# A change to a kernel

A Trainium2 kernel in raw Bass. Each change is traced through the code before it is run; then its result is given, and at the end why.

## The inputs

From the reference program:

~~~python
kernel_name = 'mk_seq_preln_d1_jaxref_r8_549cf1'
_drawn_inputs = setup_inputs
def setup_inputs(seed: int=0):
    np.random.seed(seed)
    _w = jnp.asarray
    def _L0_attn_setup():
        import jax, jax.numpy as jnp
        import numpy as np
        EPS = 1e-05
        HEADS = 16
        DIM_HEAD = 64
        SCALE = DIM_HEAD ** (-0.5)
        def _layernorm(x, g, b):
            mu = jnp.mean(x, axis=-1, keepdims=True)
            var = jnp.var(x, axis=-1, keepdims=True)
            return (x - mu) * jax.lax.rsqrt(var + EPS) * g + b
        key = jax.random.key(seed)
        ks = jax.random.split(key, 4)
        b, n, dim = (2, 256, 128)
        inner = HEADS * DIM_HEAD
        x = jax.random.normal(ks[0], (b, n, dim), dtype=jnp.float32)
        Wq = jax.random.normal(ks[1], (dim, inner), dtype=jnp.float32) * dim ** (-0.5)
        Wkv = jax.random.normal(ks[2], (dim, 2 * DIM_HEAD), dtype=jnp.float32) * dim ** (-0.5)
        Wo = jax.random.normal(ks[3], (inner, dim), dtype=jnp.float32) * inner ** (-0.5)
        return {'x': x, 'ln1_g': jnp.ones((dim,), jnp.float32), 'ln1_b': jnp.zeros((dim,), jnp.float32), 'Wq': Wq, 'Wkv': Wkv, 'Wo': Wo, 'ln2_g': jnp.ones((dim,), jnp.float32), 'ln2_b': jnp.zeros((dim,), jnp.float32)}
    _L0_attn_in = _L0_attn_setup()
    def _L0_ffn_setup():
        import jax, jax.numpy as jnp
        import numpy as np
        H = 128
        F = 512
        E = 8
        TOP_K = 2
        B, S = (1, 256)
        key = jax.random.key(seed)
        k0, k1, k2, k3 = jax.random.split(key, 4)
        hidden_states = jax.random.normal(k0, (B, S, H), dtype=jnp.float32)
        gate_w = jax.random.normal(k1, (E, H), dtype=jnp.float32) * 0.02
        gate_up_w = jax.random.normal(k2, (E, 2 * F, H), dtype=jnp.float32) * 0.02
        down_w = jax.random.normal(k3, (E, H, F), dtype=jnp.float32) * 0.02
        return {'hidden_states': hidden_states, 'gate_w': gate_w, 'gate_up_w': gate_up_w, 'down_w': down_w}
    _L0_ffn_in = _L0_ffn_setup()
    _d = {'L0_attn_x': _L0_attn_in['x'], 'L0_attn_ln1_g': _L0_attn_in['ln1_g'], 'L0_attn_ln1_b': _L0_attn_in['ln1_b'], 'L0_attn_Wq': _L0_attn_in['Wq'], 'L0_attn_Wkv': _L0_attn_in['Wkv'], 'L0_attn_Wo': _L0_attn_in['Wo'], 'L0_attn_ln2_g': _L0_attn_in['ln2_g'], 'L0_attn_ln2_b': _L0_attn_in['ln2_b'], 'L0_ffn_gate_w': _L0_ffn_in['gate_w'], 'L0_ffn_gate_up_w': _L0_ffn_in['gate_up_w'], 'L0_ffn_down_w': _L0_ffn_in['down_w']}
    _x0 = _d['L0_attn_x']
    _d['L0_attn_x'] = jax.random.normal(jax.random.fold_in(jax.random.key(seed), 1), (4, 512, 128), dtype=_x0.dtype)
    del _x0
    return _d
def setup_inputs(seed=0):
    import zlib
    import numpy as np
    out = dict(_drawn_inputs(seed))
    spreads = {'L0_attn_ln1_g': (1.0, 0.2),
     'L0_attn_ln1_b': (0.0, 0.1),
     'L0_attn_ln2_g': (1.0, 0.2),
     'L0_attn_ln2_b': (0.0, 0.1)}
    factors = {'L0_ffn_gate_w': 8.0, 'L0_ffn_gate_up_w': 8.0, 'L0_ffn_down_w': 8.0}
    for name, (base, spread) in spreads.items():
        noise = np.random.default_rng([zlib.crc32(name.encode()), seed]).standard_normal(out[name].shape)
        drawn = base * np.exp(spread * noise) if base else spread * noise
        out[name] = jnp.asarray(drawn.astype(out[name].dtype))
    for name, factor in factors.items():
        out[name] = (out[name] * factor).astype(out[name].dtype)
    return out
~~~

## The kernel

This version passes the check below. Parts that the changes do not touch are left out, as marked.

~~~python
from contextlib import ExitStack
import concourse.bass as bass
from concourse import mybir
F32 = mybir.dt.float32
F32R = mybir.dt.float32r
U32 = mybir.dt.uint32
ALU = mybir.AluOpType
ACT = mybir.ActivationFunctionType
AX_X = mybir.AxisListType.X
P = 128
HEADS = 16
DH = 64
EPS = 1e-5
UH = 8
UP = UH // 2
JT = 4
TOP_K = 2
Q_SLOTS = 10
SUM_SLOTS = 6
RAW_SLOTS = 5
SPREAD = 32
LOW_ROW = 32
def attention_schedule(units):
    slots, lead = UH * JT, MAX_LEAD
    placed = []
    def place(slot, order, kind, u, a):
        placed.append((slot, order, (kind, u, a)))
    for n, kind in enumerate(IN_STEPS):
        place(FIRST_V_AT if kind in ("V", "VC") else -1000 + n, 4, kind, 0, 0)
        for b in range(1, units // 2):
            place(2 * slots * (b - 1) + IN_AT[n] + (LATER if b == 1 else 0), 4, kind, b, 0)
    for b in range(units // 2 - 1):
        at, lag = (AFTER_AT, 2) if b < units // 2 - 2 else (LATE_AFTER_AT, 0.25)
        for n, kind in enumerate(AFTER_STEPS):
            place(2 * slots * (b + 1) + at[n], 4, kind, b, 0)
        for n in range(TOP_K * JT if b < units // 2 - 2 else EARLY_SENDS):
            place(2 * slots * (b + 1) + at[AFTER_STEPS.index("PLACE")] + lag * n, 4.5, "SEND", b, n)
    for pair in range(units * UP):
        u, p = divmod(pair, UP)
        at = (-30, -11, *FIRST_Q_AT)[pair] if pair < 4 else 8 * pair - 19 - lead
        place(at, 3, "Q", u, p)
        place(at + 1, 3, "QHI", u, p)
        place(-8 if pair == 1 else at + 1, 4, "QLO", u, p)
        for jt in range(JT):
            place(8 * pair + PV_AT[jt], 2, "PV", u, p * JT + jt)
        place(8 * pair + PV_AT[-1] + 1, 1, "RAW", u, p)
    for n in range(units * slots):
        u, a = divmod(n, slots)
        place(n, 0, "EXP", u, a)
        place(n - 15 if n < 12 else (n - 12) // 2 if n < 32 else n - 16 - lead, 1, "MAX", u, a)
    for n, (head, _) in enumerate(shifts(units)):
        place(FIRST_SHIFT_AT[n] if n < 2 else JT * head - lead + 1, 3, "SHIFT", n, 0)
    for u in range(units):
        after = slots * (u + 1)
        if u < units - 1:
            place(after + SUM_AT[0], 5, "SUM", u, 0)
            place(after + SUM_AT[1], 5, "SUM", u, 1)
            for n, kind in enumerate(RECIP_STEPS):
                place(after + RECIP_AT[n], 5, kind, u, 0)
            for c in range(UP):
                place(after + NORM_AT[c], 5, "NORM", u, c)
                place(after + NORM_AT[c] + OUT_LAG, 5, "OUT", u, c)
        else:
            for c, at in enumerate(LAST_SUM_AT):
                place(after + at, 6, "SUM", u, c)
            for n, (kind, a) in enumerate(LAST_STEPS):
                place(after + LAST_SUM_AT[1] + 1, 9 + n, kind, u, a)
    return [step for _, _, step in sorted(placed, key=lambda entry: entry[:2])]
MAX_LEAD = 6
IN_STEPS = ("STAT0", "APPLY0", "XT", "XL", "K", "KL", "V", "VC")
IN_AT = (5, 14, 18, 18, 21, 22, 25, 26)
AFTER_AT = (29, 30, 33, 45, 51, 52, 54, 54, 55, 57, 58, 60, 61, 63, 65, 67, 69, 84, 88, 92, 95)
LATE_AFTER_AT = (29, 30, 33, 40, 45, 47, 48, 48, 49, 50, 52, 53, 54, 54.5, 55, 55, 56, 58, 59, 60, 61)
PV_AT = (6, 8, 9, 11)
NORM_AT = (14, 17, 19, 22)
OUT_LAG = 5
RECIP_STEPS = ("SUMS", "SPREAD", "RECIP", "GATHER")
RECIP_AT = (6, 6, 9, 9)
SUM_AT = (-7, 5)
LAST_SUM_AT = (-7, 4)
LAST_STEPS = (("SUMS", 0), ("SPREAD", 0), ("RECIP", 0), ("GATHER", 0), ("NORM", 0), ("NORM", 1), ("OUT", 0),
              ("NORM", 2), ("OUT", 1), ("NORM", 3), ("OUT", 2), ("OUT", 3))
FIRST_Q_AT = (-3, 3)
FIRST_SHIFT_AT = (-7.5, 2)
FIRST_V_AT = 5
LATER = 8
VECTOR_HEADS = (7,)
WQ_PAIRS = (0, 1, 2, 4, 8)
BUSY = {"start": 20, "K": 8, "MAX": 5, "V": 3, "rows": 1}
def shifts(units):
    return [(0, 2), (2, 2)] + [(head, 4) for head in range(4, units * UH, 4)]
EXPERTS = 8
SLOT = P
ROW = P + 2
NOWHERE = 1 << 20
LIST_TILES = (9, 8)
FIRST_TILES = sum(LIST_TILES)
RAW_TILES = 6
EARLY_ROWS = 2
OPEN = 3
EARLY_SENDS = 0
AFTER_STEPS = ("YT", "YSTAT", "YADD", "XSTAT", "XNORM", "X3T", "LOGIT", "CHOOSE0", "CHOOSE1", "CHOOSE2",
               "CHOOSE3", "CHOOSE4", "CHOOSE5", "CHOOSE6", "CHOOSE7", "RANK", "PLACE", "LIST0", "LIST1", "LIST2", "LIST3")
def kernel_body(nc, x, ln1_g, ln1_b, wq, wkv, wo, ln2_g, ln2_b, gate_wT, gate_upT, downT,
                              eye, head_rows, sum_rows, low_parts, lower, out):
    NB, S, D = x.shape
    T = NB * S
    TPB = S // P
    E = gate_wT.shape[1]
    F = gate_upT.shape[2] // 2
    FC = F // P
    UNITS = NB * HEADS // UH
    PAIRS = HEADS // 2
    SCALE = float(DH) ** -0.5
    assert D == P and S == 4 * P and JT == TPB and UNITS == 2 * NB
    x_t = x.rearrange("b (p t) d -> b p t d", t=TPB)
    out_t = out.rearrange("b (p t) d -> b p t d", t=TPB)
    sorted_rows = nc.dram_tensor("sorted_rows", [(E + 1) * T, ROW], F32).ap()
    parts = nc.dram_tensor("parts", [TOP_K * T, P], F32).ap()
    NT = (TOP_K * T + E * (SLOT - 1)) // SLOT
    REST = NT - FIRST_TILES
    JS = T // SLOT
    for count, batches in ((LIST_TILES[0], NB - 2), (FIRST_TILES, NB - 1)):
        assert count * SLOT < TOP_K * batches * S - E * (SLOT - 1) + SLOT
    LB = NB - 1
    FILLS = (E + 1) * T // S
    steps = attention_schedule(UNITS)
    shift_heads = shifts(UNITS)
    first_heads = [head for head, _ in shift_heads]
    last_unit = UNITS - 1
    with ExitStack() as whole:
        def sb(stack, name, shape, dt=F32):
            return stack.enter_context(nc.sbuf_tensor(name, shape, dt))
        def ps(stack, name, shape):
            return stack.enter_context(nc.psum_tensor(name, shape, F32))
        def sem(name):
            return whole.enter_context(nc.semaphore(name))
        ident = sb(whole, "ident", [P, P])
        minus_half = sb(whole, "minus_half", [P, TPB])
        stats = sb(whole, "stats", [P, TPB, 6])
        moments = sb(whole, "moments", [P, TPB, 2])
        var_eps = sb(whole, "var_eps", [P, TPB])
        rstd = sb(whole, "rstd", [P, TPB])
        neg_mean = sb(whole, "neg_mean", [P, TPB])
        offset = sb(whole, "offset", [P, TPB])
        x1 = sb(whole, "x1", [P, NB * TPB, P])
        yT = sb(whole, "yT", [P, S])
        z = sb(whole, "z", [P, TPB, P])
        x3 = sb(whole, "x3", [P, TPB, P])
        x3T = yT
        xr = sb(whole, "xr", [P, TOP_K, TPB, ROW])
        ids = sb(whole, "ids", [P, NB, TOP_K, TPB], U32)
        before = sb(whole, "before", [P, P])
        ones = sb(whole, "ones", [P, P])
        bases = sb(whole, "bases", [P, E])
        steps_of = sb(whole, "steps_of", [P, E, JS])
        places = sb(whole, "places", [P, REST])
        g2 = sb(whole, "g2", [P, P])
        b2 = sb(whole, "b2", [P, P])
        gw = sb(whole, "gw", [P, E])
        tri = sb(whole, "tri", [P, E, E])
        most = sb(whole, "most", [P, TPB])
        over = sb(whole, "over", [P, TPB])
        pr = sb(whole, "pr", [P, TPB, E])
        cmp = sb(whole, "cmp", [P, TPB, E, E])
        eqs = sb(whole, "eqs", [P, TPB, E, E])
        cnt = sb(whole, "cnt", [P, TPB, E])
        picked = sb(whole, "picked", [P, TPB, E])
        pick = sb(whole, "pick", [P, TOP_K, TPB, E])
        upto = sb(whole, "upto", [P, TPB + 1, E])
        rank = sb(whole, "rank", [P, TPB, E])
        of_pick = sb(whole, "of_pick", [P, TOP_K, TPB, E])
        share = sb(whole, "share", [P, TOP_K, TPB])
        place_f = sb(whole, "place_f", [P, TOP_K, TPB])
        place_i = sb(whole, "place_i", [P, TOP_K, TPB], U32)
        more = sb(whole, "more", [P, E])
        more_upto = sb(whole, "more_upto", [P, E])
        begun = sb(whole, "begun", [P, E + 1])
        turned_from = sb(whole, "turned_from", [P, E])
        taken = sb(whole, "taken", [P, E])
        passed = sb(whole, "passed", [P, REST, E])
        tile_e = sb(whole, "tile_e", [P, REST])
        tile_j = sb(whole, "tile_j", [P, REST])
        tile_at = sb(whole, "tile_at", [P, 2, NT], U32)
        steps_more = sb(whole, "steps_more", [P, E, JS])
        raw_w = sb(whole, "raw_w", [P, E * 2 * F])
        xs_early = sb(whole, "xs_early", [P, EARLY_ROWS, ROW])
        psums = sb(whole, "psums", [P, SUM_SLOTS, S])
        sumsel = sb(whole, "sumsel", [P, 3, 32])
        headsel = sb(whole, "headsel", [P, UP, P], F32R)
        sums = sb(whole, "sums", [P, S])
        spread = sb(whole, "spread", [P, SPREAD])
        rinv = sb(whole, "rinv", [P, SPREAD])
        halves = sb(whole, "halves", [P, 2, SPREAD], F32R)
        rhl = sb(whole, "rhl", [P, S], F32R)
        raw = sb(whole, "raw", [P, RAW_SLOTS, S])
        ao = sb(whole, "ao", [P, 2, S])
        wof = sb(whole, "wof", [P, PAIRS, P])
        q_ps = ps(whole, "q_ps", [P, S])
        pv_ps = ps(whole, "pv_ps", [P, S])
        sum_ps = ps(whole, "sum_ps", [P, S])
        y_ps = ps(whole, "y_ps", [P, S])
        assert (NB - 1) % 2 == 1 and E == EXPERTS and S % SLOT == 0
        half_set = sem("half_set")
        idle_set = sem("idle_set")
        x1_in = [sem(f"x1_in{b}") for b in range(NB)]
        consts_in = sem("consts_in")
        consts2_in = sem("consts2_in")
        ln_stats = sem("ln_stats")
        ln_rstd = sem("ln_rstd")
        dve_own = sem("dve_own")
        pool_own = sem("pool_own")
        y_ready = sem("y_ready")
        xn_ready = sem("xn_ready")
        y_turned = sem("y_turned")
        z_ready = sem("z_ready")
        y_normed = sem("y_normed")
        y_added = sem("y_added")
        x1_offset = sem("x1_offset")
        x3_ready = sem("x3_ready")
        x3_turned = sem("x3_turned")
        x3T_ready = sem("x3T_ready")
        logit_mm = sem("logit_mm")
        logit_less = sem("logit_less")
        prob_exp = sem("prob_exp")
        consts_set = sem("consts_set")
        x3_copied = sem("x3_copied")
        rows_filled = sem("rows_filled")
        picked_ready = sem("picked_ready")
        rank_mm = sem("rank_mm")
        rank_read = sem("rank_read")
        place_ready = sem("place_ready")
        rows_sent = sem("rows_sent")
        tiles_ready = sem("tiles_ready")
        w_in = [sem(f"w_in{e}") for e in range(E)]
        down_mm = sem("down_mm")
        xs_in = [sem(f"xs_in{k}") for k in range(FIRST_TILES)] + [sem(f"xs_pair{n}") for n in range((REST + 1) // 2)]
        def tile_in(k):
            return k if k < FIRST_TILES else FIRST_TILES + (k - FIRST_TILES) // 2
        def tiles_with(k):
            return sum(tile_in(n) == tile_in(k) for n in range(NT))
        count = {"dve": 0, "pool": 0, "ln": 0, "ln_pool": 0, "ln_dve": 0}
        def link(dve, ins):
            ins.then_inc(dve_own, 1)
            count["dve"] += 1
            dve.wait_ge(dve_own, count["dve"])
        def link_pool(pool, ins):
            ins.then_inc(pool_own, 1)
            count["pool"] += 1
            pool.wait_ge(pool_own, count["pool"])
        norm_of = {"STAT0": xn_ready, "YSTAT": y_normed, "XSTAT": x3_ready}
        applied = [(norm_of[kind], b + 2 if kind == "STAT0" else b + 1) for kind, b, _ in
                   [*steps, *((kind, LB, 0) for kind in AFTER_STEPS)] if kind in norm_of]
        def ln_moments(dve, tile):
            if count["ln_dve"]:
                dve.wait_ge(ln_rstd, count["ln_dve"])
            count["ln_dve"] += 1
            for t in range(TPB):
                last = nc.vector.bn_stats(stats[:, t, :], tile[:, t, :])
            link(dve, last)
            for t in range(TPB):
                last = nc.vector.bn_aggr(moments[:, t, :], stats[:, t, :])
            last.then_inc(ln_stats, 1)
        def ln_rsqrt(pool, twice=False):
            scale, add = (1.0 + EPS, EPS * EPS) if twice else (1.0, EPS)
            count["ln_pool"] += 1
            pool.wait_ge(ln_stats, count["ln_pool"])
            if count["ln_pool"] >= 2:
                pool.wait_ge(*applied[count["ln_pool"] - 2])
            nc.gpsimd.tensor_scalar(neg_mean[:, :], moments[:, :, 0], -1.0, 1.0, ALU.mult, ALU.mult)
            link_pool(pool, nc.gpsimd.tensor_scalar(var_eps[:, :], moments[:, :, 1], scale, add, ALU.mult, ALU.add))
            link_pool(pool, nc.gpsimd.tensor_tensor(rstd[:, :], var_eps[:, :], minus_half[:, :], ALU.pow))
            nc.gpsimd.tensor_tensor(offset[:, :], neg_mean[:, :], rstd[:, :], ALU.mult).then_inc(ln_rstd, 1)
        def ln_apply(act, dst, src, tiles=range(TPB)):
            count["ln"] += 1
            act.wait_ge(ln_rstd, count["ln"])
            for t in tiles:
                last = nc.scalar.activation(dst[:, t, :], src[:, t, :], ACT.Identity, bias=offset[:, t:t + 1],
                                            scale=rstd[:, t:t + 1])
            return last
        def after_bank_read(kind, b):
            return {"YT": (z_ready, b + 1), "X3T": (x3T_ready, b + 1), "LOGIT": (logit_less, b + 1),
                    "RANK": (rank_read, b + 1)}[kind]
# ... lines 284 to 337 left out
        def add_offset(pool, b):
            tiles = x1[:, b * TPB:(b + 1) * TPB, :]
            pool.wait_ge(xn_ready, b + 2)
            pool.wait_ge(consts2_in, 64)
            nc.gpsimd.tensor_tensor(tiles, tiles, b2[:, :].unsqueeze(1).broadcast_to([P, TPB, P]),
                                    ALU.add).then_inc(x1_offset, 1)
# ... lines 344 to 366 left out
        def send_rows(i):
            n, t = divmod(i, TPB)
            nc.gpsimd.indirect_dma_start(
                out=sorted_rows, out_offset=bass.IndirectOffsetOnAxis(ap=place_i[:, n, t:t + 1], axis=0),
                in_=xr[:, n, t, :], in_offset=None, bounds_check=E * T - 1,
                oob_is_err=False).then_inc(rows_sent, 16)
        def last_norms(dve, kind, tiles, bank):
            def moments_of(tile):
                for t in range(TPB):
                    last = nc.vector.bn_stats(stats[:, t, :], tile[:, t, :])
                link(dve, last)
                for t in range(TPB):
                    last = nc.vector.bn_aggr(moments[:, t, :], stats[:, t, :])
                link(dve, last)
                nc.vector.tensor_scalar(var_eps[:, :], moments[:, :, 1], EPS, None, ALU.add).then_inc(ln_stats, 1)
                count["ln_dve"] += 1
                link(dve, nc.vector.tensor_scalar(neg_mean[:, :], moments[:, :, 0], -1.0, None, ALU.mult))
# ... lines 384 to 491 left out
        def list_tiles(dve, kind, n):
# ... lines 493 to 525 left out
            if kind == "LIST3":
# ... lines 527 to 530 left out
                link(dve, nc.vector.tensor_scalar(tile_e[:, 0:count], tile_e[:, 0:count], float(E - 1), None, ALU.min))
                at = slice(first, first + count)
                nc.vector.tensor_copy(tile_at[:, 0, at], tile_e[:, 0:count])
                nc.vector.tensor_copy(tile_at[:, 1, at], tile_j[:, 0:count]).then_inc(tiles_ready, 1)
        tile_expert = []
        def load_expert(pe, k):
            tile_expert.append(pe.value_load(tile_at[0:1, 0, k:k + 1], min_val=0, max_val=E - 1))
        def load_gate_up(sp, e):
            sp.dma_start(raw_w[:, e * 2 * F:(e + 1) * 2 * F], gate_upT[e]).then_inc(w_in[e], 16)
        def load_rows(sp, k, dst):
            at = sp.value_load(tile_at[0:1, 1, k:k + 1], min_val=0, max_val=(E + 1) * T - SLOT)
            sp.dma_start(dst, sorted_rows[bass.ds(at, SLOT), :]).then_inc(xs_in[tile_in(k)], 16)
        names = """wkv_in wq_in wo_in ones_set wkv_split wq_split headsel_set
            x_turned xnT_sb xh_ready xl_ready k_mm kh_ready kl_ready v_mm v_ready
# ... lines 545 to 552 left out
        def vector_sums(head):
            return head // UH == last_unit and head % UH in VECTOR_HEADS
# ... lines 555 to 557 left out
        def sums_done(eng, heads):
            eng.wait_ge(head_sum, sum(h < heads for h in gpsimd_heads))
            if any(h < heads for h in vector_heads):
                eng.wait_ge(vec_sum, sum(h < heads for h in vector_heads))
        def tail_vector(dve, kind, u, a):
            if kind == "RECIP":
# ... lines 564 to 568 left out
                nc.vector.tensor_tensor(halves[:, 1, :], rinv[:, :], halves[:, 0, :].bitcast(F32),
                                        ALU.subtract).then_inc(recip_done, 1)
            if kind == "NORM":
                k = u * UP + a
                dve.wait_ge(norm_mm, k + 1)
# ... lines 574 to 615 left out
        def tail_tensor(pe, kind, u, a):
            b = u // 2
            if kind == "SUM":
                k = 2 * u + a
                sums_done(pe, 4 * (k + 1))
# ... lines 621 to 627 left out
                last.then_inc(sum_mm, 1)
            if kind == "NORM":
                k = u * UP + a
                pe.wait_ge(rhl_in, 32 * (u + 1))
# ... lines 632 to 635 left out
            if kind == "OUT":
# ... lines 637 to 643 left out
                nc.tensor.matmul(y_ps[:, :], wof[:, c, :], ao[:, k % 2, :], start=c == 0,
                                 stop=c == PAIRS - 1).then_inc(out_mm, 1)
        last_pv = max(n for n, step in enumerate(steps) if step[0] == "PV")
        tail_steps = [step for step in steps[last_pv:] if step[0] in ("RAW", *RECIP_STEPS, "NORM", "OUT")]
        assert all(step in tail_steps or step[0] in ("PV", "SUM") for step in steps[last_pv:])
        steps = [step for step in steps if step not in tail_steps]
        with ExitStack() as att:
# ... lines 651 to 681 left out
            def rows_came(eng, n):
                eng.wait_ge(mrow_in[n % 2], 16 * sum(heads // 2 for _, heads in shift_heads[n % 2:n + 1:2]))
            def k_bank(b):
                return pv_ps if b == 0 else q_ps
# ... lines 686 to 738 left out
                def split(raw_ap, high, low, done):
                    link_pool(pool, nc.gpsimd.tensor_scalar(high, raw_ap, 1.0, 1.0, ALU.mult, ALU.mult))
                    nc.gpsimd.tensor_tensor(low, raw_ap, high.bitcast(F32), ALU.subtract).then_inc(done, 1)
# ... lines 742 to 808 left out
            def _(dve):
                nc.vector.memset(kly[DH:DH + 1, :, :].bitcast(F32), 1.0).then_inc(ones_set, 1)
                link(dve, nc.vector.memset(less_max[:, :, :].bitcast(F32), 0.0))
                for kind, u, a in steps:
# ... lines 813 to 835 left out
                    if kind == "KL":
                        dve.wait_ge(kh_ready, b + 1)
                        nc.vector.tensor_tensor(kly[0:DH, b % 2, :], k_bank(b)[0:DH, :],
                                                khh[0:DH, b % 2, :].bitcast(F32),
                                                ALU.subtract).then_inc(kl_ready, 1)
                    if kind == "QLO":
                        for hd in range(2):
                            h = 2 * (u * UP + a) + hd
# ... lines 844 to 886 left out
            def _(act):
                for kind, u, a in steps:
# ... lines 889 to 902 left out
                    if kind == "VC":
                        act.wait_ge(v_mm, b + 1)
                        nc.scalar.activation(v[:, b % 2, :, :], q_ps[:, 0:TPB * DH].rearrange("p (t d) -> p t d", d=DH),
                                             ACT.Copy).then_inc(v_ready, 1)
                    if kind == "QHI":
                        k = u * UP + a
                        act.wait_ge(q_mm, k + 1)
# ... lines 910 to 934 left out
            def _(pe):
                def product(dst, wh, wl, mh, ml, start, stop):
                    nc.tensor.matmul(dst, wh, mh, start=start, stop=False, skip_group_check=True)
                    nc.tensor.matmul(dst, wl, mh, start=False, stop=False, skip_group_check=True)
                    return nc.tensor.matmul(dst, wh, ml, start=False, stop=stop, skip_group_check=True)
                def bank_read(kind, u, a):
                    if kind in AFTER_STEPS:
                        return after_bank_read(kind, u)
                    return {"XT": (xnT_sb, u + 1), "K": (kl_ready, u + 1), "V": (v_ready, u + 1),
                            "Q": (q_lo, 2 * (u * UP + a + 1))}[kind]
                def keep_busy(times):
                    for _ in range(times):
                        nc.tensor.matmul(y_ps[:, :], idle_rows[:, 0:P], idle_rows, start=True, stop=True)
# ... lines 948 to 951 left out
                for kind, u, a in steps:
# ... lines 953 to 1017 left out
                    if kind == "PV":
                        pair, jt = divmod(a, JT)
                        k = u * UP + pair
                        pe.wait_ge(exp_done, k * 2 * JT + JT + jt + 1)
                        if a == 0:
# ... lines 1023 to 1030 left out
                        if jt == JT - 1:
                            last.then_inc(pv_mm, 1)
                    if (kind, u, a) == ("SUM", last_unit, 1):
                        pe.wait_ge(tiles_ready, 1)
                        for k in range(OPEN):
# ... lines 1036 to 1039 left out
        with ExitStack() as moe:
            GU, DN = 2 * F, FC * P
# ... lines 1042 to 1044 left out
            EOW = 16
# ... lines 1046 to 1062 left out
            def rows(k):
                if k < EARLY_ROWS:
                    return xs_early[:, k, :]
                return xs_first[:, k - EARLY_ROWS, :] if k < FIRST_TILES else xs_rest[:, k - FIRST_TILES, :]
# ... lines 1067 to 1072 left out
            BETWEEN = {"YT": 3, "YSTAT": 3, "YADD": 4, "XSTAT": 4, "XNORM": 5, "X3T": 6, "LOGIT": 6, "CHOOSE0": 6, "CHOOSE1": 7,
# ... lines 1074 to 1076 left out
            SEND_AT = 9
            ROW_SENDS = range(SEND_AT, SEND_AT + TOP_K * TPB * 2 // 3 + 1)
            assert SEND_AT >= BETWEEN["PLACE"] and EOW >= TOP_K * TPB + 4
            BEHIND = ("LOGIT",)
            def between(k):
                return [kind for kind in AFTER_STEPS if BETWEEN[kind] == k]
            def results_due(k):
                due = 0
                for turn in range(3, k + 1):
                    step = 1
                    if turn in ROW_SENDS:
                        step = 0
                    elif turn >= ROW_SENDS.stop:
                        step = 1 + (turn - ROW_SENDS.stop) % 2
                    due = min(due + step, turn - 2, NT)
                return due
            VECTOR_LOW = 3
            def low_gate_up(eng, e, done):
                eng.wait_ge(wh_ready, e + 1)
                cols = slice(e * GU, (e + 1) * GU)
                eng.tensor_tensor(wl[:, cols], raw_w[:, cols], wh[:, cols].bitcast(F32), ALU.subtract).then_inc(done, 1)
            def low_gate_up_pieces(pool, e):
                pool.wait_ge(wh_ready, e + 1)
                for n in range(2):
                    cols = slice(e * GU + n * F, e * GU + (n + 1) * F)
                    nc.gpsimd.tensor_tensor(wl[:, cols], raw_w[:, cols], wh[:, cols].bitcast(F32),
                                            ALU.subtract).then_inc(wl_pool, 1)
                    pool.wait_ge(wl_pool, 2 * (e - VECTOR_LOW) + n + 1)
            def sent(eng, k):
                eng.wait_ge(parts_sent[k % EOW], 16 * (k // EOW + 1))
# ... lines 1107 to 1109 left out
                def load_down(e):
                    sp.dma_start(wd[:, e * DN:(e + 1) * DN].rearrange("p (c n) -> p c n", n=P),
                                 downT[e].rearrange("(c p) n -> p c n", p=P)).then_inc(wd_in, 16)
# ... lines 1113 to 1138 left out
                def send(k):
                    pool.wait_ge(eow_ready, k + 1)
                    nc.gpsimd.indirect_dma_start(
                        out=parts, out_offset=bass.IndirectOffsetOnAxis(ap=rows(k)[:, P + 1:P + 2].bitcast(U32), axis=0),
                        in_=eow[:, k % EOW, :], in_offset=None, bounds_check=TOP_K * T - 1,
                        oob_is_err=False).then_inc(parts_sent[k % EOW], 16)
# ... lines 1145 to 1159 left out
            def _(dve):
                def x_low(k):
                    dve.wait_ge(xeh_ready, k + 1)
                    if k >= 2:
                        dve.wait_ge(up_mm, k - 1)
                    nc.vector.tensor_tensor(xel[:, k % 2, :], xt_ps[:, :], xeh[:, k % 2, :].bitcast(F32),
                                            ALU.subtract).then_inc(xel_ready, 1)
                def hidden(k):
                    dve.wait_ge(gelu_done, k + 1)
                    dve.wait_ge(up_mm, k + 1)
                    if k >= 2:
                        dve.wait_ge(ht_mm, k - 1)
                    nc.vector.tensor_tensor(ha[:, k % 2, :], up_ps[:, k % 2, :], gl[:, k % 2, :],
                                            ALU.mult).then_inc(ha_ready, 1)
                def weigh(k):
                    dve.wait_ge(down_mm, k + 1)
                    if k >= EOW:
                        sent(dve, k - EOW)
                    nc.vector.tensor_scalar(eow[:, k % EOW, :], down_ps[:, :], rows(k)[:, P:P + 1], None,
                                            ALU.mult).then_inc(eow_ready, 1)
# ... lines 1180 to 1182 left out
                low_gate_up(dve, 1, wl_ready)
                tail_vector(dve, "NORM", last_unit, 0)
                low_gate_up(dve, 2, wl_ready)
                tail_vector(dve, "NORM", last_unit, 1)
                hidden(1)
                tail_vector(dve, "NORM", last_unit, 2)
                tail_vector(dve, "NORM", last_unit, 3)
                hidden(2)
                for k in range(OPEN, NT + 3):
# ... lines 1192 to 1205 left out
                def high_weights(e):
                    gate_up = slice(e * GU, (e + 1) * GU)
                    act.wait_ge(w_in[e], 16)
                    nc.scalar.activation(wh[:, gate_up], raw_w[:, gate_up], ACT.Copy).then_inc(wh_ready, 1)
                def x_high(k):
                    act.wait_ge(xt_mm, k + 1)
                    if k >= 2:
                        act.wait_ge(up_mm, k - 1)
                    nc.scalar.activation((xe if k < RAW_TILES else xeh)[:, k % 2, :], xt_ps[:, :],
                                         ACT.Copy).then_inc(xeh_ready, 1)
                def gelu(k):
                    act.wait_ge(gate_mm, k + 1)
                    if k >= 2:
                        act.wait_ge(ha_ready, k - 1)
                    nc.scalar.activation(gl[:, k % 2, :], gate_ps[:, k % 2, :], ACT.Gelu).then_inc(gelu_done, 1)
                def take_turned(k):
                    act.wait_ge(ht_mm, k + 1)
                    if k >= 2:
                        act.wait_ge(down_mm, k - 1)
                    nc.scalar.activation(ht[:, k % 2, :], ht_ps[:, :], ACT.Copy).then_inc(ht_ready, 1)
# ... lines 1226 to 1255 left out
            def _(pe):
                def turn_in(k):
                    if k == 0:
                        pe.wait_ge(raw_ready, UNITS * UP)
                    elif k <= RAW_TILES:
                        pe.wait_ge(xeh_ready, k)
                    else:
                        pe.wait_ge(xel_ready, k - RAW_TILES)
                    pe.wait_ge(xs_in[tile_in(k)], 16 * tiles_with(k))
                    nc.tensor.transpose(xt_ps[:, :], rows(k)[:, 0:P], ident[:, :]).then_inc(xt_mm, 1)
                def weights(k, of_each, first, width):
                    return bass.ds(tile_expert[k] * of_each + first, width)
                def times(dst, k, first):
                    cols = weights(k, GU, first, F)
                    if k < RAW_TILES:
                        return nc.tensor.matmul(dst, xe[:, k % 2, :], raw_w[:, cols], start=True, stop=True)
                    nc.tensor.matmul(dst, xeh[:, k % 2, :], wh[:, cols], start=True, stop=False)
                    nc.tensor.matmul(dst, xeh[:, k % 2, :], wl[:, cols], start=False, stop=False)
                    return nc.tensor.matmul(dst, xel[:, k % 2, :], wh[:, cols], start=False, stop=True)
                def turn_hidden(k):
                    pe.wait_ge(ha_ready, k + 1)
                    if k >= 1:
                        pe.wait_ge(ht_ready, k)
                    for c in range(FC):
                        part = slice(c * P, (c + 1) * P)
                        last = nc.tensor.transpose(ht_ps[:, part], ha[:, k % 2, part], ident[:, :])
                    last.then_inc(ht_mm, 1)
                def down(k):
                    pe.wait_ge(ht_ready, k + 1)
                    if k >= 1:
                        pe.wait_ge(eow_ready, k)
                    else:
                        pe.wait_ge(ao_ready, UNITS * UP)
                    for c in range(FC):
                        last = nc.tensor.matmul(down_ps[:, :], ht[:, k % 2, c * P:(c + 1) * P],
                                                wd[:, weights(k, DN, c * P, P)], start=c == 0, stop=c == FC - 1)
                    last.then_inc(down_mm, 1)
                def between_step(kind):
                    if kind in ("X3T", "LOGIT", "RANK"):
                        pe.wait_ge(*after_bank_read({"X3T": "YT", "LOGIT": "X3T", "RANK": "LOGIT"}[kind], LB))
                    after_tensor(pe, kind, LB, bank)
                def gate(k):
                    if k < RAW_TILES:
                        pe.wait_ge(xeh_ready, k + 1)
                    else:
                        pe.wait_ge(xel_ready, k + 1 - RAW_TILES)
                    if k >= 2:
                        pe.wait_ge(gelu_done, k - 1)
                    times(gate_ps[:, k % 2, :], k, 0).then_inc(gate_mm, 1)
                def up(k):
                    if k >= 2:
                        pe.wait_ge(ha_ready, k - 1)
                    times(up_ps[:, k % 2, :], k, F).then_inc(up_mm, 1)
                def keep_busy(times):
                    for _ in range(times):
                        nc.tensor.matmul(ht_ps[:, :], headsel[:, 0, :], headsel[:, :, :].rearrange("p k c -> p (k c)"),
                                         start=True, stop=True)
# ... lines 1313 to 1322 left out
                turn_in(2)
                tail_tensor(pe, "NORM", last_unit, 0)
                gate(2)
                tail_tensor(pe, "NORM", last_unit, 1)
                tail_tensor(pe, "OUT", last_unit, 0)
                tail_tensor(pe, "NORM", last_unit, 2)
                turn_hidden(0)
                tail_tensor(pe, "OUT", last_unit, 1)
                tail_tensor(pe, "NORM", last_unit, 3)
                up(2)
                tail_tensor(pe, "OUT", last_unit, 2)
# ... lines 1334 to 1376 left out
def kernel(**inputs):
# ... lines 1378 to 1381 left out
    def plain(name):
        return _np.ascontiguousarray(inputs[name])
    def turned(name, *axes):
        return _np.ascontiguousarray(_np.transpose(_np.asarray(inputs[name]), axes))
# ... lines 1386 to 1394 left out
    for name, a in data.items():
        arrays[f"in_{name}"] = a
        args.append(nc.dram_tensor(f"in_{name}", a.shape, _mybir.dt.from_np(a.dtype), kind="ExternalInput").ap())
    out = nc.dram_tensor("out_0", data["x"].shape, F32, kind="ExternalOutput").ap()
# ... lines 1399 to 1402 left out
~~~

## The check

Each version is built for the chip and then run in the instruction-level simulator with its race detector on. The run must end, and the outputs must be finite and agree with the reference within bounds. A version can fail by a data race, a semaphore race, a deadlock, NaN or inf, wrong values, a read of memory that it has not written, or a refusal by the build. The simulator fills memory that was never written with NaN and refuses most reads of bytes that still belong to an earlier tile. The race detector takes semaphore waits and drains, with what follows from them, as order. Queue order serves between TensorE's matmuls and transposes, except in the row-tile case below; on another engine it does not order a compute instruction's write after an earlier compute instruction's read, whatever the distance. It also counts as data races, when nothing orders them, two engines on one PSUM bank and 32-partition quadrant, reads included; two matmuls from different row tiles of one tiling mode into one bank and quadrant; and two Pool instructions in which different Q7 cores both read or both write the same 16 partitions, the cores being counted from each operand's start partition. A wait on an engine's compute instruction covers its earlier compute instructions. Most reads of SBUF or PSUM bytes last written under another tensor's name are refused, padding included.

## Change 1, to the kernel above

~~~diff
--- before.py
+++ after.py
@@ -37,10 +37,14 @@
             place(2 * slots * (b + 1) + at[AFTER_STEPS.index("PLACE")] + lag * n, 4.5, "SEND", b, n)
     for pair in range(units * UP):
         u, p = divmod(pair, UP)
-        at = (-30, -11, *FIRST_Q_AT)[pair] if pair < 4 else 8 * pair - 19 - lead
-        place(at, 3, "Q", u, p)
-        place(at + 1, 3, "QHI", u, p)
-        place(-8 if pair == 1 else at + 1, 4, "QLO", u, p)
+        if pair < 4:
+            at = (-30, -11, *FIRST_Q_AT)[pair]
+            place(at, 3, "Q", u, p)
+            place(at + 1, 3, "QHI", u, p)
+            place(-8 if pair == 1 else at + 1, 4, "QLO", u, p)
+        else:
+            for n, kind in enumerate(("Q", "QHI", "QLO")):
+                place(8 * pair - 25, 1.5 + 0.1 * n, kind, u, p)
         for jt in range(JT):
             place(8 * pair + PV_AT[jt], 2, "PV", u, p * JT + jt)
         place(8 * pair + PV_AT[-1] + 1, 1, "RAW", u, p)
@@ -53,12 +57,12 @@
     for u in range(units):
         after = slots * (u + 1)
         if u < units - 1:
-            place(after + SUM_AT[0], 5, "SUM", u, 0)
-            place(after + SUM_AT[1], 5, "SUM", u, 1)
+            place(after + SUM_AT[0], 2.5, "SUM", u, 0)
+            place(after + SUM_AT[1], 2.5, "SUM", u, 1)
             for n, kind in enumerate(RECIP_STEPS):
                 place(after + RECIP_AT[n], 5, kind, u, 0)
             for c in range(UP):
-                place(after + NORM_AT[c], 5, "NORM", u, c)
+                place(after + NORM_AT[c], 1.5, "NORM", u, c)
                 place(after + NORM_AT[c] + OUT_LAG, 5, "OUT", u, c)
         else:
             for c, at in enumerate(LAST_SUM_AT):
@@ -68,16 +72,16 @@
     return [step for _, _, step in sorted(placed, key=lambda entry: entry[:2])]
 MAX_LEAD = 6
 IN_STEPS = ("STAT0", "APPLY0", "XT", "XL", "K", "KL", "V", "VC")
-IN_AT = (5, 14, 18, 18, 21, 22, 25, 26)
+IN_AT = (5, 13, 17, 17, 21, 22, 25, 26)
 AFTER_AT = (29, 30, 33, 45, 51, 52, 54, 54, 55, 57, 58, 60, 61, 63, 65, 67, 69, 84, 88, 92, 95)
 LATE_AFTER_AT = (29, 30, 33, 40, 45, 47, 48, 48, 49, 50, 52, 53, 54, 54.5, 55, 55, 56, 58, 59, 60, 61)
-PV_AT = (6, 8, 9, 11)
-NORM_AT = (14, 17, 19, 22)
-OUT_LAG = 5
+PV_AT = (7, 7, 11, 11)
+NORM_AT = (15, 19, 21, 23)
+OUT_LAG = 4
 RECIP_STEPS = ("SUMS", "SPREAD", "RECIP", "GATHER")
-RECIP_AT = (6, 6, 9, 9)
-SUM_AT = (-7, 5)
-LAST_SUM_AT = (-7, 4)
+RECIP_AT = (8, 8, 10, 10)
+SUM_AT = (-5, 7)
+LAST_SUM_AT = (-5, 4)
 LAST_STEPS = (("SUMS", 0), ("SPREAD", 0), ("RECIP", 0), ("GATHER", 0), ("NORM", 0), ("NORM", 1), ("OUT", 0),
               ("NORM", 2), ("OUT", 1), ("NORM", 3), ("OUT", 2), ("OUT", 3))
 FIRST_Q_AT = (-3, 3)
~~~

### Trace

1. Hunks in diff order.
 - Pairs 4 and up place Q, QHI and QLO all at slot `8 * pair - 25`, orders 1.5, 1.6, 1.7 (q_ps, q_mm, q_lo).
 - Non-last SUM gets order 2.5 and NORM order 1.5 (psums, sum_ps, ao, norm_mm, out_mm).
 - IN_AT moves APPLY0 14 to 13, and XT and XL 18 to 17.
 - PV_AT becomes (7,7,11,11), NORM_AT (15,19,21,23), OUT_LAG 4, RECIP_AT (8,8,10,10), SUM_AT (-5,7), LAST_SUM_AT (-5,4).
 - No buffer, shape or instruction is added. Only the list that every engine walks is reordered.

2. Sizes: units = 8, slots = 32, UP = 4, 32 pairs, lead = 6. The old Q slot was `8 * pair - 19 - 6`, so Q keeps its slot (pair 4: 7, pair 16: 103, pair 31: 223). QHI and QLO come one slot sooner. MAX of pair p starts at 8p-22, still after QLO. Q_SLOTS = 10 means pair p reuses pair p-5, whose last EXP is at 8p-33, before 8p-25. This closes.

3. Is q_ps still handed over in list order? For b=2, XT is at 81, K at 85, KL at 86, Q at 87, V at 89, VC at 90, and the next Q at 95. The previous Q was at 79. For b=1, the extra 8 gives XT at 25, K at 29 and V at 33, with Q at 23, 31 and 39. Each user follows the previous reader's step. Late X3T sits at 192+47 = 239, while the last Q is at 223. `bank_read` names "Q": `2 * (u * UP + a + 1)` on q_lo, which matches two QLO pieces per pair.

4. PV waits `exp_done >= k * 2 * JT + JT + jt + 1`. At slot 8k+7, EXP 8k+7 has order 0 and precedes it, so jt=0 (8k+5) and jt=3 at 8k+11 (8k+8) are both met by earlier steps. RAW is at 8k+12 and the next pair's PV at 8k+15, so pv_ps alternates as before. The first PV at 7 follows V at 5.

5. The last-PV assertion: pair 31 gives its last PV at 259, order 2. RAW is at 260, SUM(7,1) at 260, and LAST_STEPS at 261. Unit 6's last OUT is at 224+27 = 251. Late AFTER ends at 253. Nothing else lands beyond 259, so the assert holds.

6. raw has 5 slots. NORM(u,0) at 32u+47 precedes RAW of pair 4u+5 at 32u+52. NORM(u,1) at 32u+51 precedes RAW 4u+6 at 32u+60. The later ones are looser.

7. psums has 6 slots. Head 8u+6 follows head 8u in the same slot. Its EXPs run 32u+24 to 32u+27, and SUM(u,0) is at 32u+27, order 2.5. Could Pool hold up the very SUM it waits for? That SUM needs heads below 8u+4, which precede it on Pool. The TensorE steps up to there shown in print do not need that head sum. The exponential buffer's depth is in left-out lines. SUM(u,1) at 32u+39 precedes the first EXP of head 8u+10 at 32u+40.

8. sum_ps: if SUM, NORM and SHIFT share a bank, their order matters. SHIFT falls at after+11 and after+27, order 3. SUM(u,1) is at +7, SUMS at +8, NORM at +15 to +23, and SUM(u+1,0) at +27, order 2.5. The old relative order was the same: SUM +5, SHIFT +11, NORM +14 to +22, SUM +25, SHIFT +27.

9. ao has two slots, so NORM k must follow OUT k-2. OUT is at +19, +23, +25, +27.
 - NORM 2 at +21 follows OUT 0 at +19.
 - NORM 3 at +23, order 1.5, now precedes OUT 1 at +23, order 5. In the old list both were at +22, order 5, with OUT 1 placed first.
 - A reuse wait would make VectorE pause at NORM 3 until TensorE reaches OUT 1.

10. What does TensorE do between those two? PV at +23 (8p+7) needs EXPs through +21 and, for pv_ps, RAW of the previous pair at +20. Both are earlier. OUT 1 needs ao_ready from NORM 1 at +19. Q at +23 was placed before NORM, so it goes first. QLO waits behind NORM 3 on VectorE, but the next q_ps user is at +25 or later, after OUT 1. No circle forms in an ordinary unit.

11. Unit 6 has NORM 3 and OUT 1 at 224+23 = 247. Late CHOOSE7 and RANK are at 192+55 = 247, order 4. TensorE's list is NORM 3, RANK, OUT 1. If RANK waits for a VectorE CHOOSE7 result, VectorE stands at NORM 3 waiting for OUT 1 behind RANK, which would be a circle. If the picks come from Pool or from CHOOSE6 at 246.5 or earlier, there is none. RANK's bank predecessor is LOGIT at 240, and logit_less should come from a step before 247. The engine and step that raise `picked_ready` are in left-out lines (after_vector, after_gpsimd, after_tensor), so this stays open.

12. Norm sharing: `applied` is computed from the list. STAT0, YSTAT and XSTAT keep their order (b=2 STAT0 69, b=0 YSTAT 94, XSTAT 109, b=3 STAT0 133). APPLY0 one slot earlier still follows STAT0 by 8. The kly halves reused at 64(b-1)+22 had their last reader at 64(b-1)-1. y_ps: OUT 3 at +27 precedes YT at +29.

13. Weighing: waits use cumulative counts that follow program order, so data races are unlikely. Step 11 is the riskiest point and would end in a hang. The printed lines show no wait that completes that circle. The riskiest new access is NORM 3's write of ao ahead of OUT 1, closed for ordinary units by TensorE's freedom to reach OUT 1. The forecast is a narrow pass, with deadlock as the alternative.

Verdict before the run: it passes the check (chance of passing: 57 in 100).

### Result

The version passed the check.

## Why change 1 passed

A near version deadlocked:

~~~text
DeadlockException: Deadlock detected!
simulate(): machine quiescent with 10 timeline(s) still parked — deadlock:
  Core 0: DVE waits for PE, PE waits for DVE.
  Core 0: DVE is stuck at I-1095 (EventSemaphore, just before kernel.py:830): x_turned (Sem178) is 1 and must be >= 2. PE I-3529 (Matmult, kernel.py:963) would add 1, but comes 4 instructions after I-3525, where PE is stuck; 2 more instructions would add to it.
  Core 0: PE is stuck at I-3525 (EventSemaphore, just before kernel.py:963): q_lo (Sem189) is 12 and must be >= 14. DVE I-1098 (TensorTensor, kernel.py:845) would add 1, but comes 2 instructions after I-1095, where DVE is stuck; 51 more instructions would add to it.
[cut]
~~~

From that version to this one (the hunks that bear on the fault; one other is left out):

~~~diff
--- before.py
+++ after.py
@@ -38,8 +38,12 @@
     for pair in range(units * UP):
         u, p = divmod(pair, UP)
-        at = (-30, -11, *FIRST_Q_AT)[pair] if pair < 4 else 8 * pair - 19 - lead
-        place(at, 3, "Q", u, p)
-        place(at + 1, 3, "QHI", u, p)
-        place(-8 if pair == 1 else at + 1, 4, "QLO", u, p)
+        if pair < 4:
+            at = (-30, -11, *FIRST_Q_AT)[pair]
+            place(at, 3, "Q", u, p)
+            place(at + 1, 3, "QHI", u, p)
+            place(-8 if pair == 1 else at + 1, 4, "QLO", u, p)
+        else:
+            for n, kind in enumerate(("Q", "QHI", "QLO")):
+                place(8 * pair - 25, 1.5 + 0.1 * n, kind, u, p)
         for jt in range(JT):
             place(8 * pair + PV_AT[jt], 2, "PV", u, p * JT + jt)
@@ -69,14 +73,14 @@
 MAX_LEAD = 6
 IN_STEPS = ("STAT0", "APPLY0", "XT", "XL", "K", "KL", "V", "VC")
-IN_AT = (5, 13, 16, 16, 21, 22, 25, 26)
-AFTER_AT = (29, 30, 33, 43, 51, 52, 54, 54, 55, 57, 58, 60, 61, 63, 65, 67, 69, 84, 88, 92, 95)
-LATE_AFTER_AT = (29, 30, 33, 41, 45, 47, 48, 48, 49, 50, 52, 53, 54, 54.5, 55, 55, 56, 58, 59, 60, 61)
-PV_AT = (6, 8, 9, 11)
-NORM_AT = (14, 17, 19, 22)
-OUT_LAG = 5
+IN_AT = (5, 13, 17, 17, 21, 22, 25, 26)
+AFTER_AT = (29, 30, 33, 45, 51, 52, 54, 54, 55, 57, 58, 60, 61, 63, 65, 67, 69, 84, 88, 92, 95)
+LATE_AFTER_AT = (29, 30, 33, 40, 45, 47, 48, 48, 49, 50, 52, 53, 54, 54.5, 55, 55, 56, 58, 59, 60, 61)
+PV_AT = (7, 7, 11, 11)
+NORM_AT = (15, 19, 21, 23)
+OUT_LAG = 4
 RECIP_STEPS = ("SUMS", "SPREAD", "RECIP", "GATHER")
-RECIP_AT = (6, 6, 9, 9)
-SUM_AT = (-7, 5)
-LAST_SUM_AT = (-7, 4)
+RECIP_AT = (8, 8, 10, 10)
+SUM_AT = (-5, 7)
+LAST_SUM_AT = (-5, 4)
 LAST_STEPS = (("SUMS", 0), ("SPREAD", 0), ("RECIP", 0), ("GATHER", 0), ("NORM", 0), ("NORM", 1), ("OUT", 0),
               ("NORM", 2), ("OUT", 1), ("NORM", 3), ("OUT", 2), ("OUT", 3))
~~~

The riskiest place is the `q_ps` handover between a query pair and `XT`. By the code, `XT` waits for the bank's previous reader, and `bank_read` gives `"Q": (q_lo, 2 * (u * UP + a + 1))`. So `QLO` must precede `XT` in VectorE's list, because VectorE's part of `XT` waits for TensorE's part (`x_turned`).

The near version had `XT` and `XL` at 16. For batch 1 that is 16 + 8 = 24, order 4. Pair 6 had `Q` at 23 and `QLO` at 24, also order 4. The sort key is `entry[:2]`, and the input steps are placed first, so the tie put `XT` before `QLO`. The message fits: PE needs `q_lo` >= 14, which is 2 * (6 + 1), and has 12. DVE waits for `x_turned` >= 2 with the `q_lo` instruction behind it. The step names are inferred from the code; the semaphores and counts are in the message.

Here `place(8 * pair - 25, 1.5 + 0.1 * n, kind, u, p)` puts pair 6's `QLO` at 23, and `IN_AT` puts `XT` at 25. Batches 2 and 3 give 79 before 81 and 143 before 145. By the same arithmetic either edit alone would remove this circle (not run). The original kernel was protected by `XT` at 26 against `QLO` at 24.

On a chip. No chip run of this version is shown, and a pass in the simulator leaves that open.

The trace in hindsight. The forecast was right. Steps 2 and 3 decided it: `QLO` moved to 8p-25 and every `q_ps` user follows the previous reader's step. Step 3 does not spell out the `XT`/`QLO` circle, which was the real risk.

Step 11 rested on left-out lines: whether RANK at 247 waits for a VectorE result stuck behind `NORM` 3. The pass settles that no such circle closes in the simulator. It likewise shows that the exponential buffer, whose depth step 7 left open, is deep enough for this order (the depth itself is not printed), and that the `ao` reuse at `NORM` 3 in steps 9 and 10 closes no circle there.

To carry over. When a schedule edit moves steps that hand over one PSUM bank, list each bank's users with its reader's slot, order and placement rank. Check that the old user's reader precedes, on its own engine, any step that waits for the new user's matmul, ties included.
